# A change to a kernel

A Trainium2 kernel in raw Bass. Each change is traced through the code before it is run; then its result is given, and at the end why.

## The inputs

The reference program's inputs, by name, type and shape:

~~~text
L0_attn_X: float32 [2, 1024, 256]
L0_attn_ln_g: float32 [256]
L0_attn_ln_b: float32 [256]
L0_attn_Wq: float32 [256, 256]
L0_attn_bq: float32 [256]
L0_attn_Wk: float32 [256, 256]
L0_attn_bk: float32 [256]
L0_attn_Wv: float32 [256, 256]
L0_attn_bv: float32 [256]
L0_attn_Wo: float32 [256, 256]
L0_attn_bo: float32 [256]
L0_ffn_U: float32 [8, 256, 64]
L0_ffn_V: float32 [8, 64, 256]
L0_ffn_W1: float32 [256, 256]
L0_ffn_b1: float32 [256]
L0_ffn_W2: float32 [256, 8]
L0_ffn_b2: float32 [8]
~~~

## The kernel

This version passes the check below. Parts that the changes do not touch are left out, as marked.

~~~python
from contextlib import ExitStack
import concourse.bass as bass
from concourse import mybir
ALU = mybir.AluOpType
ACT = mybir.ActivationFunctionType
AX = mybir.AxisListType
F32 = mybir.dt.float32
BF16 = mybir.dt.bfloat16
F32R = mybir.dt.float32r
I32 = mybir.dt.int32
P = 128
HEADS = 16
DH = 16
HPG = 4
VW = 32
CHUNK = 512
TPC = CHUNK // P
LN_EPS = 1e-5
MASKED = -1e30
FLT_MAX = 3.4028235e38
RSQRT_MAGIC = float(0x5F3759DF)
DVE_RING, ACT_RING = 4, 3
STACKS = 4
PROBS = 3
TERMS, PARTS = 6, 3
ROWS = TERMS * DH
RES = 3
def max_units(tiles):
    units = []
    for t in range(tiles):
        for k0 in range(0, (t + 1) * P, CHUNK):
            w = min(CHUNK, (t + 1) * P - k0)
            n = 4 if w == P else 2 if w == 2 * P else 1
            units += [(t, k0, w, tuple(range(j, j + n)), k0 + w == (t + 1) * P) for j in range(0, HPG, n)]
    return units
def on_vector(g, unit):
    return g >= 2 and unit[4] and len(unit[3]) == 1
def block_units(tiles, g, c):
    mine = [u for u, unit in enumerate(max_units(tiles)) if unit[0] // TPC == c]
    if g == c == 0:
        mine.sort(key=lambda u: max_units(tiles)[u][3][-1] >= HPG // 2)
    return mine
def score_steps(tiles):
    return [(c, kt, max(kt * P, c * CHUNK), kt == TPC * (c + 1) - 1)
            for c in range(tiles // TPC) for kt in range(TPC * (c + 1))]
# ... lines 46 to 56 left out
    order, issued, due = [], 0, []
# ... lines 58 to 71 left out
    def target(k):
        for (k0, n0), (k1, n1) in zip(course, course[1:]):
            if k < k1:
                return n0 + (n1 - n0) * (k - k0) / (k1 - k0)
        return len(todo)
    issue_max(course[0][1])
    opening, order = order, []
# ... lines 79 to 99 left out
    for ev in order:
# ... lines 101 to 105 left out
        if pending and (ev[0] == "qk" or age > 3):
            out.append(pending)
            pending = None
        if ev[0] == "qk":
            pending, age = ("part", *ev[1:]), 0
    return out
def woven(*lists):
    at = sorted(((i + 0.5) / len(l), n, i) for n, l in enumerate(lists) for i in range(len(l)))
    return [lists[n][i] for _, n, i in at]
def program_order(batches, groups, tiles, parts):
    C = tiles // TPC
    ks, pairs = range(parts), range(0, tiles, 2)
    def chunk_tiles(c):
        return range(c * TPC, (c + 1) * TPC)
    def begin(b, c):
        return ([("xt", b, c, k) for k in ks] + [("qk", b, m, c, w) for m in ks for w in range(2)]
                + [("stack", b, 0, c)])
    def residual(b, c):
        return [("ot", b, c, k) for k in ks] + [
            ("r1", b, t) for t in pairs if t in chunk_tiles(c)] + [("ln2", b, c * TPC, TPC)]
    def mixture(b, c):
        return ([("x1t", b, c, k) for k in ks], [("h", b, c, k) for k in ks] + [("lg", b, c), ("weigh", b, c)])
    def maps(b, c):
        ts = chunk_tiles(c)
        o = [[("vx", b, t)] * (t in ts) + [("avt", b, t - 1)] * (t - 1 in ts) + [("u", b, t - 2)] * (t - 2 in ts)
             for t in range(ts[0], ts[-1] + 3)]
        return [e for part in o for e in part]
    half = len(pairs) // 2
    vs = [[("v", b, t) for t in pairs] for b in range(batches)]
    third = [[("ln3", b, c * TPC, TPC) for c in range(C)] for b in range(batches)]
    order = ([("load", 0)] + [("ln1", 0, c * TPC, TPC) for c in range(C)] + begin(0, 0) + [("stack", 0, 1, 0)]
             + begin(0, 1)[:parts] + vs[0][:2])
    for b in range(batches):
        nb = b + 1
        res = [residual(b, c) for c in range(C)]
        mix = [mixture(b, c) for c in range(C)]
        m = [maps(b, c) for c in range(C)]
        beside = {35: res[0][:parts], 36: res[0][parts:parts + 1], 37: res[0][parts + 1:-1], 38: res[0][-1:], 40: mix[0][0],
                  41: mix[0][1][:parts], 42: mix[0][1][parts:], 43: [("alpha", b, 0)] + m[0][:1], 44: m[0][1:2],
                  45: m[0][2:4], 46: m[0][4:5] + m[0][6:7], 47: m[0][5:6], 48: m[0][7:8]}
        if nb == batches:
            beside[47] = beside[47 + 1] = []
        if nb < batches:
            beside[30] = [("early", nb)]
            beside[41] = beside[41] + [("ln1", nb, 0, TPC)]
            beside[49] = [("xt", nb, 0, k) for k in ks]
            beside[43] += [("ln1", nb, TPC, TPC)]
        if b == 0:
            beside[9] = [("fold", 0)]
            for i, (name, k) in enumerate((name, k) for name in ("1", "vt") for k in ks):
                beside[24 + i] = beside.get(24 + i, []) + [("halve", 0, name, k)]
# ... lines 157 to 160 left out
            beside[k] = [("stack", b, g, c)] + beside.get(k, [])
        opening, rest = attention_order(b, groups, tiles, beside)
        qks = begin(b, 1)[parts:]
        if b == 0:
            at_split = opening.index(("split", 0, 0, 0))
            order += qks + woven(opening[:at_split], vs[0][2:3]) + [opening[at_split]] + vs[0][3:] + opening[at_split + 1:]
        else:
            order += qks[:3] + woven(qks[3:-1], before[:5], opening[:5]) + qks[-1:]
            order += woven(before[5:], opening[5:], vs[b][:1]) + third[b - 1][1:] + vs[b][1:]
        order += rest
        turned, mixed = mix[1]
        ot, (r4, r6, n) = res[1][:parts], res[1][parts:]
        if nb < batches:
            first, second = begin(nb, 0), begin(nb, 1)
            before = m[1]
            qk, (here, xt, later) = first[parts:-1], (first[-1:], second[:parts], [("stack", nb, 1, 0)])
            order += qk[:1] + ot + m[0][8:10] + [r4, r6, n] + qk[1:2] + m[0][10:11] + qk[2:3] + [("load", nb)] + turned
            order += qk[3:] + here + later + xt + mixed[:-2] + m[0][11:] + mixed[-2:] + third[b][:1] + [("alpha", b, 1)]
        else:
            order += m[0][5:6] + ot + m[0][7:8] + [r4, r6, n] + m[0][8:11] + turned + m[0][11:] + mixed
            order += [("alpha", b, 1)] + m[1][:2] + third[b][:1] + m[1][2:7] + [("ln3", b, TPC, 1)] + m[1][7:9] + [("ln3", b, TPC + 1, 1)]
            order += m[1][9:] + [("ln3", b, TPC + 2, 2)]
    return order
def block_kernel(nc, x, vecs, rows, wq, wk, wv, wo, w1, w2, vt, ut, out):
    NB, S, D = x.shape
    T = S // P
    C = S // CHUNK
    KC = D // P
    E = w2.shape[1]
    ER = vt.shape[1]
    RC = ER // P
    G = HEADS // HPG
    units, steps = max_units(T), score_steps(T)
    U, ST = len(units), len(steps)
    order = with_parts(program_order(NB, G, T, KC))
    quick = [ev for ev in order if ev == ("ln1", 0, 0, TPC) or ev[0] == "ln2"
             or ev[0] == "ln3" and ev[1] == NB - 1]
    x_v = x.rearrange("b (t p) d -> b p t d", p=P)
    out_v = out.rearrange("b (t p) d -> b p t d", p=P)
    with ExitStack() as ctx:
        def sb(name, shape, dt=F32):
            return ctx.enter_context(nc.sbuf_tensor(name, shape, dt))
        def sem(name):
            return ctx.enter_context(nc.semaphore(name))
# ... lines 205 to 207 left out
        w_1 = sb("w_1", [P, 2, KC, D], F32R)
        w_2 = sb("w_2", [P, KC, E])
        v_t = sb("v_t", [P, 2, KC, ER], F32R)
        u_t = sb("u_t", [P, RC, D])
        cols = sb("cols", [P, 5, KC])
        flat = sb("flat", [P, 2 * D + E])
        bv = sb("bv", [P, KC])
        ident = sb("ident", [P, P])
# ... lines 216 to 218 left out
        x_in = sb("x_in", [P, T, D])
        x1 = sb("x1", [P, T, D])
# ... lines 221 to 229 left out
        mres = sb("mres", [P, HPG, TPC])
        mhl = sb("mhl", [P, 2, PARTS, HPG, TPC], BF16)
        mrow = sb("mrow", [PARTS * HPG * TPC, 2, P], BF16)
        av_raw = sb("av_raw", [P, 2, CHUNK])
        rs = sb("rs", [P, TPC, HPG])
        st6 = sb("st6", [P, T, 6])
        mv = sb("mv", [P, T, 2])
        nv = sb("nv", [P, 4, TPC])
        rstd = sb("rstd", [P, T])
        eps = sb("eps", [P, 1])
        root = sb("root", [P, len(quick), 2, TPC])
        lg = sb("lg", [P, C, TPC, E])
        le = sb("le", [P, C, TPC, E])
        sm = sb("sm", [P, C, TPC])
        alpha = sb("alpha", [P, C, TPC, E])
        o_t = h_t = sb("o_t", [P, KC, CHUNK])
        x1_t = sb("x1_t", [P, 2, KC, CHUNK], F32R)
        avx = sb("avx", [P, 2, ER])
        avt = sb("avt", [P, 2, ER])
        o_sb = y = x1
# ... lines 250 to 253 left out
        xt = pr[2][:].rearrange("p (c k) s -> p c k s", c=C)
        ps = ctx.enter_context(nc.psum_tensor("ps", [P, 8, CHUNK], F32))
        values_bank = ps[:, DVE_RING + ACT_RING, :]
# ... lines 257 to 259 left out
        s_w = {n: sem(f"s_w_{n}") for n in ("qk", "v", "o", "1", "2", "vt", "ut")}
# ... lines 261 to 263 left out
        s_mask = sem("s_mask")
        s_one_minus = sem("s_one_minus")
        s_minus = sem("s_minus")
        s_ones = sem("s_ones")
        s_bo = sem("s_bo")
        s_dve = sem("s_dve")
        s_eps = sem("s_eps")
        s_variance = sem("s_variance")
        s_log = sem("s_log")
        s_root = sem("s_root")
        s_xh = sem("s_xh")
        s_act_full = sem("s_act_full")
        s_act_free = sem("s_act_free")
        s_dve_full = sem("s_dve_full")
        s_dve_free = sem("s_dve_free")
        s_weight_near = sem("s_weight_near")
        s_weight_far = sem("s_weight_far")
        s_near = sem("s_near")
        s_high = sem("s_high")
        s_mid = sem("s_mid")
# ... lines 284 to 288 left out
        s_value = sem("s_value")
        s_drain = sem("s_drain")
        s_x1 = sem("s_x1_done")
        s_logits = sem("s_logits")
        s_weighed = sem("s_weighed")
        s_y = sem("s_y")
        s_out = sem("s_out")
        def count(*kinds):
            return {ev: n + 1 for n, ev in enumerate(e for e in order if e[0] in kinds)}
        n_act = count("xt", "v", "score", "rows", "ot", "h", "avt")
        n_dve = count("qk", "fold", "max", "turn", "r1", "lg", "x1t", "vx", "u")
        n_near, n_halve, n_far = count("x1t"), count("halve"), count("far")
        n_high, n_part = count("qk"), count("part")
        n_weigh = count("weigh")
        n_variance = count("ln1", "r1", "u")
        n_root = {ev: n + 1 for n, ev in enumerate(quick)}
        def normalised(kind):
            done = [e for e in order if e[0] == kind]
            return {ev: sum(e[3] for e in done[:n + 1]) for n, ev in enumerate(done)}
        n_ln1, n_ln2, n_ln3 = normalised("ln1"), normalised("ln2"), normalised("ln3")
        n_logits = count("lg")
        n_split, n_rows = count("split"), count("rows")
        n_value, n_drain = count("value"), count("drain")
        on_diagonal = [s for s, (c, kt, q0, _) in enumerate(steps) if q0 == kt * P]
        n_causal = {ev: n + 1 for n, ev in enumerate(e for e in order if e[0] == "value" and e[3] in on_diagonal)}
        LOADS = 16 * 6
        first_unit, first_of_half = set(), {}
        for g in range(G):
            for c in range(C):
                mine = block_units(T, g, c)
                first_unit.add((g, mine[0]))
                for h in range(2):
                    u = next(u for u in mine if any(j // 2 == h for j in units[u][3]))
                    first_of_half.setdefault((g, u), []).append(h)
        def act_bank(ev):
            return ps[:, DVE_RING + (n_act[ev] - 1) % ACT_RING, :]
        def dve_bank(ev):
            return ps[:, (n_dve[ev] - 1) % DVE_RING, :]
        def probs(b, g, s):
            return pr[(n_value["value", b, g, s] - 1) % PROBS]
        def xh(b, c):
            return early_xh[c] if b else pr[0][:, 2 * c:2 * c + 2].rearrange("p h (t d) -> p (h t) d", d=D)
        def stored(b):
            return sum(ev[1] < b for ev in n_ln3)
        def part(w, c, n):
            return parts(w, c)[:, n]
        def parts(w, c):
            return qk_raw[:, w, c].bitcast(BF16).rearrange("p (n m s) -> p n m s", n=PARTS, m=KC)
        def stack_of(b, g):
            return (b * G + g) % STACKS
        def last_step(c):
            return [s for s in range(ST) if steps[s][0] == c][-1]
        def span(c):
            return slice(c * CHUNK, (c + 1) * CHUNK)
        def tile(t):
            return slice(t * P, (t + 1) * P)
        block = ctx.enter_context(nc.Block())
        @block.sync
        def _(sp):
            def weight(dst, src, name):
                sp.dma_start(dst, src.rearrange("(k p) n -> p k n", p=P)).then_inc(s_w[name], 16)
            for ev in order:
                kind, b = ev[:2]
# ... lines 352 to 409 left out
        def _(pool):
# ... lines 411 to 428 left out
            for ev in order:
# ... lines 430 to 442 left out
                if kind == "value" and ev in n_causal:
                    _, _, g, s = ev
                    q0 = steps[s][2]
                    blk = probs(b, g, s)[:, :, q0 % CHUNK:q0 % CHUNK + P]
                    pool.wait_ge(s_act_free, n_act["score", b, g, s, HPG - 1])
                    pool.affine_select(out=blk, in_=blk, compare_op=ALU.is_ge, fill=0.0, base=0,
                                       pattern=[[0, HPG], [1, P]], channel_multiplier=-1).then_inc(s_causal, 1)
        @block.scalar
        def _(act):
            nc.scalar.preload_act_table_set("natural_log_exp_and_others")
            act.wait_ge(s_one_minus, 1)
            def constant_rows(i):
                nc.scalar.activation(stk[i][ROWS:ROWS + PARTS].rearrange("p c h s -> p (c h s)").bitcast(F32),
                                     minus[ROWS:ROWS + PARTS, :].bitcast(F32).to_broadcast([PARTS, C * HPG * CHUNK // 2]),
                                     ACT.Copy).then_inc(s_minus, 1)
            constant_rows(0)
            for ev in order:
                kind, b = ev[:2]
                if ev in n_root:
                    first, second = root[:, n_root[ev] - 1, 0, :ev[3]], root[:, n_root[ev] - 1, 1, :ev[3]]
                    before = {"ln1": ev, "ln2": ("r1", b, ev[2] + ev[3] - 2), "ln3": ("u", b, ev[2] + ev[3] - 1)}[kind]
                    act.wait_ge(s_eps, 1)
                    act.wait_ge(s_variance, n_variance[before])
                    nc.scalar.activation(first, mv[:, ev[2]:ev[2] + ev[3], 1], ACT.Ln, bias=eps[:, 0:1]).then_inc(s_log, 1)
                    act.wait_ge(s_log, n_root[ev])
                    nc.scalar.activation(second, first, ACT.Exp, scale=-0.5).then_inc(s_root, 1)
                    if ev == quick[0]:
                        constant_rows(1)
                        act.wait_ge(s_cols, 16)
                if kind == "v" and b == 0 and ev[2] in (0, 2):
                    constant_rows(2 + ev[2] // 2)
                if kind == "halve":
                    _, _, name, k = ev
                    whole, split = split_weights[name]
                    act.wait_ge(s_w[name], 16)
                    nc.scalar.activation(split[:, 0, k], whole[:, k], ACT.Copy).then_inc(s_weight_near, 1)
                if kind == "x1t":
                    _, _, c, k = ev
                    act.wait_ge(s_dve_full, n_dve[ev])
                    nc.scalar.activation(x1_t[:, 0, k, :], dve_bank(ev), ACT.Copy).then_inc(s_near, 1)
                if kind in ("xt", "ot", "h"):
                    _, _, c, k = ev
                    act.wait_ge(s_act_full, n_act[ev])
                    if kind == "xt":
                        ins = nc.scalar.activation(xt[:, c, k, :], act_bank(ev), ACT.Identity,
# ... lines 488 to 490 left out
                    else:
                        ins = nc.scalar.activation(o_t[:, k, :], act_bank(ev), ACT.Copy)
                    ins.then_inc(s_act_free, 1)
                if kind == "rows":
                    _, _, g, c = ev
# ... lines 496 to 502 left out
                if kind == "v":
                    t = ev[2]
                    act.wait_ge(s_act_full, n_act[ev])
                    nc.scalar.activation(va[:, t:t + 2, :, 0:DH], act_bank(ev).rearrange("p (t h d) -> p t h d", t=2, h=HEADS),
                                         ACT.Copy).then_inc(s_act_free, 1)
                if kind == "qk":
                    _, _, m, c, w = ev
                    act.wait_ge(s_dve_full, n_dve[ev])
                    nc.scalar.activation(part(w, c, 0)[:, m], dve_bank(ev),
                                         ACT.Identity, bias=cols[:, 2 + w, m:m + 1]).then_inc(s_high, 1)
                if kind == "part":
                    _, _, m, c, w = ev
                    act.wait_ge(s_dve_free, n_dve["qk", b, m, c, w])
                    nc.scalar.activation(part(w, c, 1)[:, m], res[:, n_part[ev] % RES], ACT.Copy).then_inc(s_mid, 1)
                if kind == "score":
                    _, _, g, s, j = ev
                    c, kt, q0, _ = steps[s]
                    n = n_value["value", b, g, s]
                    if j == 0 and n > PROBS:
                        act.wait_ge(s_value, n - PROBS)
                    act.wait_ge(s_act_full, n_act[ev])
                    nc.scalar.activation(probs(b, g, s)[:, j, q0 - c * CHUNK:], act_bank(ev)[:, q0 - c * CHUNK:],
                                         ACT.Exp, scale=DH ** -0.5).then_inc(s_act_free, 1)
                if kind == "drain":
                    _, _, g, c = ev
                    act.wait_ge(s_value, n_value["value", b, g, last_step(c)])
                    n = n_drain[ev]
                    if n > 2:
                        before = [e for e in order if e[0] == "drain"][n - 3]
                        act.wait_ge(s_dve_full, n_dve["turn", *before[1:]])
                    nc.scalar.activation(av_raw[:, n % 2, :], values_bank, ACT.Copy).then_inc(s_drain, 1)
                if kind == "weigh":
                    c = ev[2]
                    act.wait_ge(s_logits, n_logits["lg", b, c])
                    nc.scalar.activation(le[:, c], lg[:, c], ACT.Exp).then_inc(s_weighed, 1)
                if kind == "avt":
                    t = ev[2]
                    act.wait_ge(s_act_full, n_act[ev])
                    if t >= 2:
                        act.wait_ge(s_dve_full, n_dve["u", b, t - 2])
                    nc.scalar.activation(avt[:, t % 2, :], act_bank(ev), ACT.Copy).then_inc(s_act_free, 1)
        @block.vector
        def _(dve):
            done = [0]
            def link(ins):
                done[0] += 1
                ins.then_inc(s_dve, 1)
                dve.wait_ge(s_dve, done[0])
            def refine_rstd(ts, ev):
                first = root[:, n_root[ev] - 1, 1, :len(ts)]
                v, t, i = (nv[:, n, :len(ts)] for n in range(3))
                span_ = slice(ts[0], ts[-1] + 1)
                link(nc.vector.tensor_scalar(v, mv[:, span_, 1], LN_EPS, None, ALU.add))
                dve.wait_ge(s_root, n_root[ev])
                link(nc.vector.tensor_tensor(t, first, first, ALU.mult))
                link(nc.vector.scalar_tensor_tensor(i, t, -0.5, v, ALU.mult, ALU.mult))
                link(nc.vector.scalar_tensor_tensor(rstd[:, span_], i, 1.5, first, ALU.add, ALU.mult))
            def make_rstd(ts):
                v, i, yy, t = (nv[:, n, :len(ts)] for n in range(4))
                span_ = slice(ts[0], ts[-1] + 1)
                link(nc.vector.tensor_scalar(v, mv[:, span_, 1], LN_EPS, None, ALU.add))
                link(nc.vector.tensor_scalar(i.bitcast(I32), v.bitcast(I32), 1, None, ALU.logical_shift_right))
                link(nc.vector.tensor_scalar(yy.bitcast(I32), i.bitcast(I32), -1.0, RSQRT_MAGIC, ALU.mult, ALU.add))
                for step in range(3):
                    link(nc.vector.tensor_tensor(t, yy, yy, ALU.mult))
                    link(nc.vector.scalar_tensor_tensor(i, t, -0.5, v, ALU.mult, ALU.mult))
                    dst = rstd[:, span_] if step == 2 else yy
                    link(nc.vector.scalar_tensor_tensor(dst, i, 1.5, yy, ALU.add, ALU.mult))
            def statistics(ts, src, ev):
                for t in ts:
                    if kind == "ln1" and b == 0 and t % 2 == 0:
                        dve.wait_ge(s_x[t // 2], 16)
                    ins = nc.vector.bn_stats(st6[:, t, :], src[:, t - ts[0], :])
                link(ins)
                for t in ts:
                    ins = nc.vector.bn_aggr(mv[:, t, :], st6[:, t, :])
                ins.then_inc(s_variance, 1)
                dve.wait_ge(s_variance, n_variance[ev])
            def normalise(ts, dst, src, sem_, ev):
                if ev in n_root:
                    refine_rstd(ts, ev)
                else:
                    make_rstd(ts)
                for t in ts:
                    nc.vector.tensor_scalar(dst[:, t - ts[0], :], src[:, t - ts[0], :], mv[:, t, 0:1], rstd[:, t:t + 1],
                                            ALU.subtract, ALU.mult).then_inc(sem_, 1)
            dve.wait_ge(s_mask, 6)
            for ev in order:
                kind, b = ev[:2]
                if kind == "ln1":
                    _, _, t, n = ev
                    if b:
                        dve.wait_ge(s_early, 16 * C * b)
                    c = t // TPC
                    src = early_x[c] if b else x_in[:, t:t + n]
                    statistics(range(t, t + n), src, ev)
                    normalise(range(t, t + n), xh(b, c), src, s_xh, ev)
                if kind == "qk":
# ... lines 601 to 607 left out
                    nc.vector.scalar_tensor_tensor(
                        res[:, n_high[ev] % RES], dve_bank(ev), cols[:, 2 + w, m:m + 1],
                        part(w, c, 0)[:, m], ALU.add, ALU.subtract).then_inc(s_dve_free, 1)
                if kind == "far":
                    _, _, name, k = ev
                    whole, split = split_weights[name]
                    dve.wait_ge(s_weight_near, n_halve["halve", *ev[1:]])
                    nc.vector.tensor_tensor(split[:, 1, k], whole[:, k], split[:, 0, k].bitcast(F32),
                                            ALU.subtract).then_inc(s_weight_far, 1)
                if kind == "x1t":
                    _, _, c, k = ev
                    dve.wait_ge(s_near, n_near[ev])
                    nc.vector.tensor_tensor(x1_t[:, 1, k, :], dve_bank(ev), x1_t[:, 0, k, :].bitcast(F32),
                                            ALU.subtract).then_inc(s_dve_free, 1)
                if kind == "fold":
                    dve.wait_ge(s_flat, 16)
                    dve.wait_ge(s_dve_full, n_dve[ev])
                    nc.vector.tensor_tensor(flat[:, D:2 * D], dve_bank(ev)[:, 0:D], flat[:, D:2 * D], ALU.add).then_inc(s_dve_free, 1)
                if kind == "max":
                    _, _, g, u = ev
                    t, k0, w, heads, _ = units[u]
                    dve.wait_ge(s_dve_full, n_dve[ev])
                    if (g, u) in first_unit and b * G + g >= 2:
                        dve.wait_ge(s_split, n_split["split", *divmod(b * G + g - 2, G), t // TPC])
                    dst = mx[:, g % 2, t // TPC, k0 // CHUNK, heads[0]:heads[-1] + 1, t % TPC]
                    if on_vector(g, units[u]):
                        nc.vector.tensor_tensor_reduce(dve_bank(ev)[:, 0:w], dve_bank(ev)[:, 0:w], causal[:, CHUNK - w:], 1.0, -FLT_MAX,
                                                       ALU.add, ALU.max, dst).then_inc(s_dve_free, 1)
                    else:
                        src = dve_bank(ev)[:, 0:len(heads) * w].rearrange("p (h k) -> p h k", k=w)
                        nc.vector.tensor_reduce(dst, src, AX.X, ALU.max).then_inc(s_dve_free, 1)
                    last_max = n_dve[ev]
                if kind == "split":
                    _, _, g, c = ev
                    dve.wait_ge(s_dve_free, last_max)
                    whole = mx[:, g % 2, c, 0]
                    if c:
                        link(nc.vector.tensor_tensor(whole, mx[:, g % 2, c, 0], mx[:, g % 2, c, 1], ALU.max))
                    if b * G + g:
                        dve.wait_ge(s_act_full, n_act["rows", *divmod(b * G + g - 1, G), c])
                    link(nc.vector.tensor_copy(mhl[:, c, 0], whole))
                    link(nc.vector.tensor_tensor(mres[:], whole, mhl[:, c, 0], ALU.subtract))
                    link(nc.vector.tensor_copy(mhl[:, c, 1], mres[:]))
                    nc.vector.tensor_tensor(mhl[:, c, 2], mres[:], mhl[:, c, 1], ALU.subtract).then_inc(s_split, 1)
                if kind == "turn":
                    _, _, g, c = ev
                    dve.wait_ge(s_dve_full, n_dve[ev])
                    if b and g == 0 and c == 0:
                        dve.wait_ge(s_out, 16 * stored(b))
                    o4 = dve_bank(ev).rearrange("p (t h v) -> p t h v", t=TPC, h=HPG)
                    link(nc.vector.reciprocal(rs[:], o4[:, :, :, DH]))
                    nc.vector.tensor_tensor(
                        o_sb[:, c * TPC:(c + 1) * TPC, g * HPG * DH:(g + 1) * HPG * DH].rearrange(
                            "p t (h d) -> p t h d", h=HPG),
                        o4[:, :, :, 0:DH], rs[:].unsqueeze(3).to_broadcast([P, TPC, HPG, DH]),
                        ALU.mult).then_inc(s_dve_free, 1)
                if kind == "r1":
                    t = ev[2]
                    dve.wait_ge(s_dve_full, n_dve[ev])
                    dve.wait_ge(s_bo, b * T + t + 2)
                    nc.vector.tensor_tensor(x_in[:, t:t + 2, :], dve_bank(ev).rearrange("p (t d) -> p t d", t=2),
                                            x_in[:, t:t + 2, :], ALU.add).then_inc(s_dve_free, 1)
                    dve.wait_ge(s_dve_free, n_dve[ev])
                    statistics((t, t + 1), x_in[:, t:t + 2], ev)
                if kind == "ln2":
                    normalise(range(ev[2], ev[2] + ev[3]), x1[:, ev[2]:ev[2] + ev[3]], x_in[:, ev[2]:ev[2] + ev[3]], s_x1, ev)
                if kind == "lg":
                    c = ev[2]
                    dve.wait_ge(s_dve_full, n_dve[ev])
                    b2 = flat[:, 2 * D:].unsqueeze(1).to_broadcast([P, TPC, E])
                    nc.vector.tensor_tensor(lg[:, c], dve_bank(ev)[:, 0:TPC * E].rearrange("p (t e) -> p t e", t=TPC), b2,
                                            ALU.add).then_inc(s_dve_free, 1)
                    dve.wait_ge(s_dve_free, n_dve[ev])
                    link(nc.vector.tensor_reduce(sm[:, c], lg[:, c], AX.X, ALU.max))
                    nc.vector.tensor_tensor(lg[:, c], lg[:, c], sm[:, c].unsqueeze(2).to_broadcast([P, TPC, E]),
                                            ALU.subtract).then_inc(s_logits, 1)
                if kind == "alpha":
                    c = ev[2]
                    dve.wait_ge(s_weighed, n_weigh["weigh", b, c])
                    link(nc.vector.tensor_reduce(sm[:, c], le[:, c], AX.X, ALU.add))
                    link(nc.vector.reciprocal(sm[:, c], sm[:, c]))
# ... lines 689 to 709 left out
        def _(pe):
            def take_act(ev):
                if n_act[ev] > ACT_RING:
                    pe.wait_ge(s_act_free, n_act[ev] - ACT_RING)
                return act_bank(ev)
            def take_dve(ev):
                if n_dve[ev] > DVE_RING:
                    pe.wait_ge(s_dve_free, n_dve[ev] - DVE_RING)
                return dve_bank(ev)
            def weights(name, b, n=16):
                if b == 0:
                    pe.wait_ge(s_w[name], n)
            def turn(bank, src, k, sem_=None, done=0):
                for i in range(TPC):
                    if sem_ is not None:
                        pe.wait_ge(sem_, done - TPC + 1 + i)
                    last = nc.tensor.transpose(bank[:, tile(i)], src[:, i, tile(k)], ident[:])
                return last
            def product(out_, lhs, rhs, n, copied=None):
                for k in range(n):
                    if copied:
                        pe.wait_ge(s_act_free, n_act[copied(k)])
                    last = nc.tensor.matmul(out_, lhs(k), rhs(k), start=(k == 0), stop=(k == n - 1))
                return last
            def part_products(out_, lhs, rhs, which, n, start=False, stop=False):
                terms = [(i, j, k) for i, j in which for k in range(n)]
                for i, j, k in terms:
                    last = nc.tensor.matmul(out_, lhs(i, k), rhs(j, k), start=start and (i, j, k) == terms[0],
                                            stop=stop and (i, j, k) == terms[-1])
                return last
            def turn_over(bank, n):
                for _ in range(n):
                    nc.tensor.matmul(bank, ident_b[:], ident_b[:].unsqueeze(1).to_broadcast([P, TPC, P]),
                                     start=True, stop=True)
# ... lines 744 to 746 left out
            for ev in order:
# ... lines 748 to 759 left out
                        by_tile = s_x1, n_ln2["ln2", b, c * TPC, TPC]
                        src = x1[:, c * TPC:(c + 1) * TPC]
                    turn(bank, src, k, *(by_tile if k == 0 else ())).then_inc(s_dve_full if kind == "x1t" else s_act_full, 1)
# ... lines 763 to 799 left out
                if kind == "rows":
                    _, _, g, c = ev
                    pe.wait_ge(s_split, n_split["split", b, g, c])
                    nc.tensor.matmul(take_act(ev)[0:PARTS * HPG * TPC, 0:P], mhl[:, c].rearrange("p a h t -> p (a h t)"),
                                     ident_b[:], start=True, stop=True).then_inc(s_act_full, 1)
                if kind == "score":
                    _, _, g, s, j = ev
                    c, kt, q0, _ = steps[s]
                    bank = take_act(ev)
                    if kt == 0 and j == 0:
                        if c and g < 2:
                            turn_over(bank, 6 if g else 13)
                        if b == c == 0:
                            pe.wait_ge(s_minus, g + 1)
                        pe.wait_ge(s_rows[c], 16 * (b * G + g + 1))
                    nc.tensor.matmul(bank[:, q0 - c * CHUNK:], stk[stack_of(b, g)][0:ROWS + PARTS, kt // TPC, j, tile(kt % TPC)],
                                     stq[stack_of(b, g)][0:ROWS + PARTS, c, j, q0 - c * CHUNK:],
                                     start=True, stop=True).then_inc(s_act_full, 1)
                if kind == "value":
                    _, _, g, s = ev
                    c, kt, q0, ends = steps[s]
                    if ev in n_causal:
                        pe.wait_ge(s_causal, n_causal[ev])
                    else:
                        pe.wait_ge(s_act_free, n_act["score", b, g, s, HPG - 1])
                    if n_value[ev] == 1:
                        pe.wait_ge(s_ones, 1)
                    if g == 0:
                        pe.wait_ge(s_act_free, n_act["v", b, kt // 2 * 2])
                    if kt == 0:
                        if n_drain["drain", b, g, c] > 1:
                            pe.wait_ge(s_drain, n_drain["drain", b, g, c] - 1)
                    for j in range(HPG):
                        last = nc.tensor.matmul(values_bank[j * VW:(j + 1) * VW, q0 - c * CHUNK:],
                                                va_rows[:, kt, (g * HPG + j) * (DH + 1):(g * HPG + j) * (DH + 1) + VW], probs(b, g, s)[:, j, q0 - c * CHUNK:],
                                                start=(kt == 0), stop=ends)
                    last.then_inc(s_value, 1)
                if kind == "turn":
                    _, _, g, c = ev
                    n = n_drain["drain", b, g, c]
                    pe.wait_ge(s_drain, n)
                    bank = take_dve(ev)
                    for i in range(TPC):
                        last = nc.tensor.transpose(bank[:, tile(i)], av_raw[:, n % 2, tile(i)], ident[:])
                    last.then_inc(s_dve_full, 1)
                if kind == "r1":
                    t = ev[2]
                    bank = take_dve(ev)
                    weights("o", b)
                    for i in range(2):
                        last = product(bank[:, i * D:(i + 1) * D], lambda k: o_t[:, k, tile((t + i) % TPC)], lambda k: w_o[:, k, :], KC,
                                       lambda k: ("ot", b, t // TPC, k))
                    last.then_inc(s_dve_full, 1)
                if kind == "h":
                    _, _, c, m = ev
                    bank = take_act(ev)
                    if b == 0:
                        pe.wait_ge(s_weight_far, n_far["far", 0, "1", KC - 1])
                    sides = lambda i, k: w_1[:, i, k, tile(m)], lambda j, k: x1_t[:, j, k, :]
                    pe.wait_ge(s_near, n_near["x1t", b, c, KC - 1])
                    part_products(bank, *sides, ((0, 0), (1, 0)), KC, start=True)
                    pe.wait_ge(s_dve_free, n_dve["x1t", b, c, KC - 1])
                    part_products(bank, *sides, ((0, 1),), KC, stop=True).then_inc(s_act_full, 1)
                if kind == "lg":
                    c = ev[2]
                    bank = take_dve(ev)
                    weights("2", b)
                    pe.wait_ge(s_act_free, n_act["h", b, c, KC - 1])
                    for i in range(TPC):
                        last = product(bank[:, i * E:(i + 1) * E], lambda k: h_t[:, k, tile(i)],
                                       lambda k: w_2[:, k, :], KC)
                    last.then_inc(s_dve_full, 1)
                if kind == "vx":
                    t = ev[2]
                    bank = take_dve(ev)
                    if b == 0:
                        pe.wait_ge(s_weight_far, n_far["far", 0, "vt", KC - 1])
                    part_products(bank, lambda i, k: x1_t[:, i, k, tile(t % TPC)], lambda j, k: v_t[:, j, k, :],
                                  ((0, 0), (0, 1), (1, 0)), KC, start=True, stop=True).then_inc(s_dve_full, 1)
# ... lines 879 to 891 left out
def kernel(**inputs):
# ... lines 893 to 897 left out
    D = x.shape[-1]
    n = D // P
    def by_pairs(v):
        return v.reshape(-1, HEADS // HPG, 2, n, DH).transpose(0, 3, 1, 2, 4).reshape(v.shape)
    def by_partition(v):
        return v.reshape(n, P).T
    vecs = np.concatenate([by_partition(v) for v in (
        a["L0_attn_ln_g"], a["L0_attn_ln_b"], by_pairs(a["L0_attn_bq"]), by_pairs(a["L0_attn_bk"]), a["L0_ffn_b1"])], axis=1)
    rows = np.concatenate([a["L0_attn_bv"], a["L0_attn_bo"], a["L0_ffn_b2"]])
    ins = {
        "x": x, "vecs": vecs, "rows": rows,
        "wq": by_pairs(a["L0_attn_Wq"]), "wk": by_pairs(a["L0_attn_Wk"]), "wv": a["L0_attn_Wv"], "wo": a["L0_attn_Wo"],
        "w1": a["L0_ffn_W1"], "w2": a["L0_ffn_W2"],
        "vt": a["L0_ffn_V"].transpose(2, 0, 1).reshape(D, -1),
        "ut": a["L0_ffn_U"].transpose(0, 2, 1).reshape(-1, D),
# ... lines 913 to 915 left out
    for name, v in ins.items():
        v = np.ascontiguousarray(v)
        arrays[f"in_{name}"] = v
        args.append(nc.dram_tensor(f"in_{name}", v.shape, mybir.dt.from_np(v.dtype), kind="ExternalInput").ap())
    out = nc.dram_tensor("out_y", x.shape, mybir.dt.from_np(x.dtype), kind="ExternalOutput").ap()
# ... lines 921 to 924 left out
~~~

## The check

Each version is built for the chip and then run in the instruction-level simulator with its race detector on. The run must end, and the outputs must be finite and agree with the reference within bounds. A version can fail by a data race, a semaphore race, a deadlock, NaN or inf, wrong values, a read of memory that it has not written, or a refusal by the build. The simulator fills memory that was never written with NaN and refuses most reads of bytes that still belong to an earlier tile. The race detector takes semaphore waits and drains, with what follows from them, as order. Queue order serves between TensorE's matmuls and transposes, except in the row-tile case below; on another engine it does not order a compute instruction's write after an earlier compute instruction's read, whatever the distance. It also counts as data races, when nothing orders them, two engines on one PSUM bank and 32-partition quadrant, reads included; two matmuls from different row tiles of one tiling mode into one bank and quadrant; and two Pool instructions in which different Q7 cores both read or both write the same 16 partitions, the cores being counted from each operand's start partition. A wait on an engine's compute instruction covers its earlier compute instructions. Most reads of SBUF or PSUM bytes last written under another tensor's name are refused, padding included.

## Change 1, to the kernel above

~~~diff
--- before.py
+++ after.py
@@ -112,6 +112,10 @@
 def woven(*lists):
     at = sorted(((i + 0.5) / len(l), n, i) for n, l in enumerate(lists) for i in range(len(l)))
     return [lists[n][i] for _, n, i in at]
+def drained_twice(b, rest, g):
+    rest = [ev for ev in rest if ev not in (("drain", b, g, 1), ("turn", b, g, 1))]
+    drain2, turn2 = ([(kind, b, p) for p in range(2)] for kind in ("drain2", "turn2"))
+    return rest + drain2, turn2
 def program_order(batches, groups, tiles, parts):
     C = tiles // TPC
     ks, pairs = range(parts), range(0, tiles, 2)
@@ -143,8 +147,6 @@
         beside = {35: res[0][:parts], 36: res[0][parts:parts + 1], 37: res[0][parts + 1:-1], 38: res[0][-1:], 40: mix[0][0],
                   41: mix[0][1][:parts], 42: mix[0][1][parts:], 43: [("alpha", b, 0)] + m[0][:1], 44: m[0][1:2],
                   45: m[0][2:4], 46: m[0][4:5] + m[0][6:7], 47: m[0][5:6], 48: m[0][7:8]}
-        if nb == batches:
-            beside[47] = beside[47 + 1] = []
         if nb < batches:
             beside[30] = [("early", nb)]
             beside[41] = beside[41] + [("ln1", nb, 0, TPC)]
@@ -167,6 +169,8 @@
         else:
             order += qks[:3] + woven(qks[3:-1], before[:5], opening[:5]) + qks[-1:]
             order += woven(before[5:], opening[5:], vs[b][:1]) + third[b - 1][1:] + vs[b][1:]
+        if nb == batches:
+            rest, turn2 = drained_twice(b, rest, groups - 1)
         order += rest
         turned, mixed = mix[1]
         ot, (r4, r6, n) = res[1][:parts], res[1][parts:]
@@ -177,8 +181,12 @@
             order += qk[:1] + ot + m[0][8:10] + [r4, r6, n] + qk[1:2] + m[0][10:11] + qk[2:3] + [("load", nb)] + turned
             order += qk[3:] + here + later + xt + mixed[:-2] + m[0][11:] + mixed[-2:] + third[b][:1] + [("alpha", b, 1)]
         else:
-            order += m[0][5:6] + ot + m[0][7:8] + [r4, r6, n] + m[0][8:11] + turned + m[0][11:] + mixed
-            order += [("alpha", b, 1)] + m[1][:2] + third[b][:1] + m[1][2:7] + [("ln3", b, TPC, 1)] + m[1][7:9] + [("ln3", b, TPC + 1, 1)]
+            ot, x1t, h, lg, weigh, alpha = ([(kind, b, p) for p in range(2)] for kind in ("ot2", "x1t2", "h2", "lg2", "weigh2", "alpha2"))
+            norm = [("ln2", b, TPC + 2 * p, 2) for p in range(2)]
+            avt2, avt3, u1, u2, u3 = m[0][7], m[0][9], m[0][8], m[0][10], m[0][11]
+            order += [*turn2, avt3, *ot, r4, u1, norm[0], r6, x1t[0], norm[1], u2, h[0], x1t[1], lg[0], weigh[0], u3, alpha[0], h[1]]
+            order += [*m[1][:1], lg[1], weigh[1], *m[1][1:2], alpha[1]]
+            order += third[b][:1] + m[1][2:7] + [("ln3", b, TPC, 1)] + m[1][7:9] + [("ln3", b, TPC + 1, 1)]
             order += m[1][9:] + [("ln3", b, TPC + 2, 2)]
     return order
 def block_kernel(nc, x, vecs, rows, wq, wk, wv, wo, w1, w2, vt, ut, out):
@@ -236,6 +244,7 @@
         mv = sb("mv", [P, T, 2])
         nv = sb("nv", [P, 4, TPC])
         rstd = sb("rstd", [P, T])
+        shift = sb("shift", [P, T])
         eps = sb("eps", [P, 1])
         root = sb("root", [P, len(quick), 2, TPC])
         lg = sb("lg", [P, C, TPC, E])
@@ -271,6 +280,7 @@
         s_variance = sem("s_variance")
         s_log = sem("s_log")
         s_root = sem("s_root")
+        s_shift = sem("s_shift")
         s_xh = sem("s_xh")
         s_act_full = sem("s_act_full")
         s_act_free = sem("s_act_free")
@@ -295,20 +305,23 @@
         s_out = sem("s_out")
         def count(*kinds):
             return {ev: n + 1 for n, ev in enumerate(e for e in order if e[0] in kinds)}
-        n_act = count("xt", "v", "score", "rows", "ot", "h", "avt")
-        n_dve = count("qk", "fold", "max", "turn", "r1", "lg", "x1t", "vx", "u")
-        n_near, n_halve, n_far = count("x1t"), count("halve"), count("far")
+        n_act = count("xt", "v", "score", "rows", "ot", "h", "avt", "ot2", "h2")
+        n_dve = count("qk", "fold", "max", "turn", "r1", "lg", "x1t", "vx", "u", "turn2", "lg2", "x1t2")
+        n_near, n_halve, n_far = count("x1t", "x1t2"), count("halve"), count("far")
         n_high, n_part = count("qk"), count("part")
-        n_weigh = count("weigh")
+        n_weigh = count("weigh", "weigh2")
         n_variance = count("ln1", "r1", "u")
         n_root = {ev: n + 1 for n, ev in enumerate(quick)}
+        shared = [ev for ev in quick if ev[1] == NB - 1 and ev[3] == 2]
+        n_shift = {ev: n + 1 for n, ev in enumerate(shared)}
         def normalised(kind):
             done = [e for e in order if e[0] == kind]
             return {ev: sum(e[3] for e in done[:n + 1]) for n, ev in enumerate(done)}
         n_ln1, n_ln2, n_ln3 = normalised("ln1"), normalised("ln2"), normalised("ln3")
-        n_logits = count("lg")
+        n_logits = count("lg", "lg2")
         n_split, n_rows = count("split"), count("rows")
-        n_value, n_drain = count("value"), count("drain")
+        n_value, n_drain = count("value"), count("drain", "drain2")
+        drains = list(n_drain)
         on_diagonal = [s for s, (c, kt, q0, _) in enumerate(steps) if q0 == kt * P]
         n_causal = {ev: n + 1 for n, ev in enumerate(e for e in order if e[0] == "value" and e[3] in on_diagonal)}
         LOADS = 16 * 6
@@ -320,6 +333,10 @@
                 for h in range(2):
                     u = next(u for u in mine if any(j // 2 == h for j in units[u][3]))
                     first_of_half.setdefault((g, u), []).append(h)
+        def turn_of(drain):
+            return (drain[0].replace("drain", "turn"), *drain[1:])
+        def pair(p):
+            return slice(2 * p * P, 2 * (p + 1) * P)
         def act_bank(ev):
             return ps[:, DVE_RING + (n_act[ev] - 1) % ACT_RING, :]
         def dve_bank(ev):
@@ -466,6 +483,11 @@
                     nc.scalar.activation(first, mv[:, ev[2]:ev[2] + ev[3], 1], ACT.Ln, bias=eps[:, 0:1]).then_inc(s_log, 1)
                     act.wait_ge(s_log, n_root[ev])
                     nc.scalar.activation(second, first, ACT.Exp, scale=-0.5).then_inc(s_root, 1)
+                    if ev in n_shift:
+                        t = ev[2] + 1
+                        src, dst, sem_ = (x_in, x1, s_x1) if kind == "ln2" else (x1, y, s_y)
+                        act.wait_ge(s_shift, n_shift[ev])
+                        nc.scalar.activation(dst[:, t, :], src[:, t, :], ACT.Identity, scale=rstd[:, t:t + 1], bias=shift[:, t:t + 1]).then_inc(sem_, 1)
                     if ev == quick[0]:
                         constant_rows(1)
                         act.wait_ge(s_cols, 16)
@@ -528,9 +550,32 @@
                     act.wait_ge(s_value, n_value["value", b, g, last_step(c)])
                     n = n_drain[ev]
                     if n > 2:
-                        before = [e for e in order if e[0] == "drain"][n - 3]
-                        act.wait_ge(s_dve_full, n_dve["turn", *before[1:]])
+                        act.wait_ge(s_dve_full, n_dve[turn_of(drains[n - 3])])
                     nc.scalar.activation(av_raw[:, n % 2, :], values_bank, ACT.Copy).then_inc(s_drain, 1)
+                if kind == "drain2":
+                    p = ev[2]
+                    act.wait_ge(s_value, n_value["value", b, G - 1, ST - 1])
+                    n = n_drain[ev]
+                    act.wait_ge(s_dve_full, n_dve[turn_of(drains[n - 3])])
+                    nc.scalar.activation(av_raw[:, n % 2, pair(p)], values_bank[:, pair(p)], ACT.Copy).then_inc(s_drain, 1)
+                if kind == "ot2":
+                    p = ev[2]
+                    act.wait_ge(s_act_full, n_act[ev])
+                    nc.scalar.activation(o_t[:, :, pair(p)], act_bank(ev).rearrange("p (k s) -> p k s", k=KC), ACT.Copy).then_inc(s_act_free, 1)
+                if kind == "x1t2":
+                    p = ev[2]
+                    act.wait_ge(s_dve_full, n_dve[ev])
+                    nc.scalar.activation(x1_t[:, 0, :, pair(p)], dve_bank(ev).rearrange("p (k s) -> p k s", k=KC), ACT.Copy).then_inc(s_near, 1)
+                if kind == "h2":
+                    p = ev[2]
+                    act.wait_ge(s_act_full, n_act[ev])
+                    for k in range(KC):
+                        ins = nc.scalar.activation(h_t[:, k, pair(p)], act_bank(ev)[:, k * 2 * P:(k + 1) * 2 * P], ACT.Relu, bias=cols[:, 4, k:k + 1])
+                    ins.then_inc(s_act_free, 1)
+                if kind == "weigh2":
+                    p = ev[2]
+                    act.wait_ge(s_logits, n_logits["lg2", b, p])
+                    nc.scalar.activation(le[:, 1, 2 * p:2 * p + 2], lg[:, 1, 2 * p:2 * p + 2], ACT.Exp).then_inc(s_weighed, 1)
                 if kind == "weigh":
                     c = ev[2]
                     act.wait_ge(s_logits, n_logits["lg", b, c])
@@ -583,10 +628,12 @@
                     refine_rstd(ts, ev)
                 else:
                     make_rstd(ts)
-                for t in ts:
+                if ev in n_shift:
+                    t = ts[-1]
+                    nc.vector.scalar_tensor_tensor(shift[:, t:t + 1], mv[:, t, 0:1], -1.0, rstd[:, t:t + 1], ALU.mult, ALU.mult).then_inc(s_shift, 1)
+                for t in ts[:1] if ev in n_shift else ts:
                     nc.vector.tensor_scalar(dst[:, t - ts[0], :], src[:, t - ts[0], :], mv[:, t, 0:1], rstd[:, t:t + 1],
                                             ALU.subtract, ALU.mult).then_inc(sem_, 1)
-            dve.wait_ge(s_mask, 6)
             for ev in order:
                 kind, b = ev[:2]
                 if kind == "ln1":
@@ -631,6 +678,7 @@
                         dve.wait_ge(s_split, n_split["split", *divmod(b * G + g - 2, G), t // TPC])
                     dst = mx[:, g % 2, t // TPC, k0 // CHUNK, heads[0]:heads[-1] + 1, t % TPC]
                     if on_vector(g, units[u]):
+                        dve.wait_ge(s_mask, 6)
                         nc.vector.tensor_tensor_reduce(dve_bank(ev)[:, 0:w], dve_bank(ev)[:, 0:w], causal[:, CHUNK - w:], 1.0, -FLT_MAX,
                                                        ALU.add, ALU.max, dst).then_inc(s_dve_free, 1)
                     else:
@@ -661,6 +709,36 @@
                             "p t (h d) -> p t h d", h=HPG),
                         o4[:, :, :, 0:DH], rs[:].unsqueeze(3).to_broadcast([P, TPC, HPG, DH]),
                         ALU.mult).then_inc(s_dve_free, 1)
+                if kind == "turn2":
+                    p = ev[2]
+                    dve.wait_ge(s_dve_full, n_dve[ev])
+                    o4 = dve_bank(ev)[:, 0:2 * P].rearrange("p (t h v) -> p t h v", t=2, h=HPG)
+                    inverse = rs[:, 2 * p:2 * p + 2]
+                    link(nc.vector.reciprocal(inverse, o4[:, :, :, DH]))
+                    nc.vector.tensor_tensor(
+                        o_sb[:, TPC + 2 * p:TPC + 2 * p + 2, (G - 1) * HPG * DH:].rearrange("p t (h d) -> p t h d", h=HPG),
+                        o4[:, :, :, 0:DH], inverse.unsqueeze(3).to_broadcast([P, 2, HPG, DH]), ALU.mult).then_inc(s_dve_free, 1)
+                if kind == "x1t2":
+                    p = ev[2]
+                    dve.wait_ge(s_near, n_near[ev])
+                    nc.vector.tensor_tensor(x1_t[:, 1, :, pair(p)], dve_bank(ev).rearrange("p (k s) -> p k s", k=KC),
+                                            x1_t[:, 0, :, pair(p)].bitcast(F32), ALU.subtract).then_inc(s_dve_free, 1)
+                if kind == "lg2":
+                    p = ev[2]
+                    mine, largest = lg[:, 1, 2 * p:2 * p + 2], sm[:, 1, 2 * p:2 * p + 2]
+                    dve.wait_ge(s_dve_full, n_dve[ev])
+                    nc.vector.tensor_tensor(mine, dve_bank(ev)[:, 0:2 * E].rearrange("p (t e) -> p t e", t=2),
+                                            flat[:, 2 * D:].unsqueeze(1).to_broadcast([P, 2, E]), ALU.add).then_inc(s_dve_free, 1)
+                    dve.wait_ge(s_dve_free, n_dve[ev])
+                    link(nc.vector.tensor_reduce(largest, mine, AX.X, ALU.max))
+                    nc.vector.tensor_tensor(mine, mine, largest.unsqueeze(2).to_broadcast([P, 2, E]), ALU.subtract).then_inc(s_logits, 1)
+                if kind == "alpha2":
+                    p = ev[2]
+                    mine, total = le[:, 1, 2 * p:2 * p + 2], sm[:, 1, 2 * p:2 * p + 2]
+                    dve.wait_ge(s_weighed, n_weigh["weigh2", b, p])
+                    link(nc.vector.tensor_reduce(total, mine, AX.X, ALU.add))
+                    link(nc.vector.reciprocal(total, total))
+                    link(nc.vector.tensor_tensor(alpha[:, 1, 2 * p:2 * p + 2], mine, total.unsqueeze(2).to_broadcast([P, 2, E]), ALU.mult))
                 if kind == "r1":
                     t = ev[2]
                     dve.wait_ge(s_dve_full, n_dve[ev])
@@ -827,8 +905,9 @@
                     if g == 0:
                         pe.wait_ge(s_act_free, n_act["v", b, kt // 2 * 2])
                     if kt == 0:
-                        if n_drain["drain", b, g, c] > 1:
-                            pe.wait_ge(s_drain, n_drain["drain", b, g, c] - 1)
+                        n = n_drain.get(("drain", b, g, c)) or n_drain["drain2", b, 0]
+                        if n > 1:
+                            pe.wait_ge(s_drain, n - 1)
                     for j in range(HPG):
                         last = nc.tensor.matmul(values_bank[j * VW:(j + 1) * VW, q0 - c * CHUNK:],
                                                 va_rows[:, kt, (g * HPG + j) * (DH + 1):(g * HPG + j) * (DH + 1) + VW], probs(b, g, s)[:, j, q0 - c * CHUNK:],
@@ -842,13 +921,48 @@
                     for i in range(TPC):
                         last = nc.tensor.transpose(bank[:, tile(i)], av_raw[:, n % 2, tile(i)], ident[:])
                     last.then_inc(s_dve_full, 1)
+                if kind == "turn2":
+                    p = ev[2]
+                    n = n_drain["drain2", b, p]
+                    pe.wait_ge(s_drain, n)
+                    bank = take_dve(ev)
+                    for i in range(2):
+                        last = nc.tensor.transpose(bank[:, tile(i)], av_raw[:, n % 2, tile(2 * p + i)], ident[:])
+                    last.then_inc(s_dve_full, 1)
+                if kind in ("ot2", "x1t2"):
+                    p = ev[2]
+                    bank = take_act(ev) if kind == "ot2" else take_dve(ev)
+                    if kind == "ot2":
+                        pe.wait_ge(s_dve_free, n_dve["turn2", b, p])
+                    else:
+                        pe.wait_ge(s_x1, n_ln2["ln2", b, TPC + 2 * p, 2])
+                    for k in range(KC):
+                        for i in range(2):
+                            last = nc.tensor.transpose(bank[:, tile(2 * k + i)], x1[:, TPC + 2 * p + i, tile(k)], ident[:])
+                    last.then_inc(s_act_full if kind == "ot2" else s_dve_full, 1)
+                if kind == "h2":
+                    p = ev[2]
+                    bank = take_act(ev)
+                    pe.wait_ge(s_near, n_near["x1t2", b, p])
+                    pe.wait_ge(s_dve_free, n_dve["x1t2", b, p])
+                    for m in range(KC):
+                        last = part_products(bank[:, m * 2 * P:(m + 1) * 2 * P], lambda i, k: w_1[:, i, k, tile(m)],
+                                             lambda j, k: x1_t[:, j, k, pair(p)], ((0, 0), (1, 0), (0, 1)), KC, start=True, stop=True)
+                    last.then_inc(s_act_full, 1)
+                if kind == "lg2":
+                    p = ev[2]
+                    bank = take_dve(ev)
+                    pe.wait_ge(s_act_free, n_act["h2", b, p])
+                    for i in range(2):
+                        last = product(bank[:, i * E:(i + 1) * E], lambda k: h_t[:, k, tile(2 * p + i)], lambda k: w_2[:, k, :], KC)
+                    last.then_inc(s_dve_full, 1)
                 if kind == "r1":
                     t = ev[2]
                     bank = take_dve(ev)
                     weights("o", b)
                     for i in range(2):
                         last = product(bank[:, i * D:(i + 1) * D], lambda k: o_t[:, k, tile((t + i) % TPC)], lambda k: w_o[:, k, :], KC,
-                                       lambda k: ("ot", b, t // TPC, k))
+                                       lambda k: ("ot2", b, t % TPC // 2) if ("ot2", b, 0) in n_act and t >= TPC else ("ot", b, t // TPC, k))
                     last.then_inc(s_dve_full, 1)
                 if kind == "h":
                     _, _, c, m = ev
~~~

### Trace

1. Hunks in order.
- `drained_twice`: drops the last group's chunk-1 `drain`/`turn`, appends two `drain2`, returns two `turn2`.
- `beside[47]`, `beside[48]` are no longer emptied for the last batch.
- The last batch calls `drained_twice`.
- The tail order is rewritten by pairs: `ot2`, `x1t2`, `h2`, `lg2`, `weigh2`, `alpha2`, two `ln2` of width 2.
- New `shift` [P, T] and `s_shift`.
- Counters take the new kinds; `shared`, `n_shift`, `drains`, `turn_of`, `pair` are added.
- ScalarE: normalises tile `ev[2]+1` of shared events, incrementing `s_x1` or `s_y`; new handlers on `av_raw`, `o_t`/`h_t`, `x1_t`, `le`.
- VectorE: writes `shift`, normalises only `ts[:1]`; the `s_mask` wait moves; new handlers on `rs`, `o_sb`, `x1_t`, `lg`, `sm`, `alpha`.
- TensorE: the `value` wait on `s_drain`, new handlers, the `r1` `copied` lambda.

2. Sizes. HEADS·DH gives D = 256, KC = 2. The unpacking `(r4, r6, n)` fits TPC = 4; `range(2)` chunks give C = 2, T = 8. `maps(b, 0)` lists vx0, vx1, avt0, vx2, avt1, u0, vx3, avt2, u1, avt3, u2, u3. Index 5 is u0, 7 avt2, 8 u1, 9 avt3, 10 u2, 11 u3, matching the new names. With `beside[47]` = u0 and `beside[48]` = avt2 restored, each appears once.

3. Which events are shared? `quick` holds every `ln2` and the last batch's `ln3`; `shared` keeps those with `ev[3] == 2`: `("ln2", b, 4, 2)`, `("ln2", b, 6, 2)`, `("ln3", b, 6, 2)`. `n_shift` is 1, 2, 3. `before` gives `("r1", b, 4)`, `("r1", b, 6)`, `("u", b, 7)`, all keys of `n_variance`.

4. Is `shift` ordered? VectorE writes `shift[:, t]` after the linked `refine_rstd` and increments `s_shift`. ScalarE does `act.wait_ge(s_shift, n_shift[ev])` before reading `rstd`, `shift` and `x_in[:, 5]`. The VectorE instruction waited on follows `r1`'s write of `x_in`, so the source is covered. VectorE waits `s_root`, which ScalarE increments before its `s_shift` wait, so no cycle forms. Column 7 is written twice (ln2, then ln3); the ScalarE read in ln2 precedes the ln3 `s_root` increment that VectorE waits on.

5. Who increments `s_x1` now? Let K be the count after `("ln2", b, 0, 4)`. For norm[0], VectorE writes `x1[:, 4]` with `.then_inc(sem_, 1)` and ScalarE writes `x1[:, 5]` with `.then_inc(sem_, 1)`. `n_ln2` gives K+2 for norm[0] and K+4 for norm[1]. Before the change only VectorE raised this semaphore in the printed lines.

6. Can `pe.wait_ge(s_x1, n_ln2["ln2", b, TPC + 2 * p, 2])` for p = 0, value K+2, be met by another pair of increments? The order is r4, u1, norm[0], r6, x1t[0], norm[1]. The later increments are VectorE's tile 6 and ScalarE's tile 7.
- VectorE queue: ln2(4), r1(6), x1t2(0), ln2(6). `x1t2` has `dve.wait_ge(s_near, n_near[ev])`; ScalarE raises `s_near` after `act.wait_ge(s_dve_full, n_dve[ev])`, which TensorE raises after the wait in question.
- ScalarE queue: ln2(4), x1t2(0), ln2(6), behind the same `s_dve_full` wait.
Both later increments follow the wait, so K+2 consists of tiles 4 and 5 alone.

7. p = 1 waits K+4, the final total: all four increments are needed. The two increments of each pair are unordered with each other, but each wait takes their full sum. A wait at K+1 or K+3 would be ambiguous: on `s_x1`, `turn` waits `done - TPC + 1 + i` only for `x1t`, and for the last batch only chunk 0 remains, at values up to K from VectorE alone.

8. `s_y`. Let Y be the count before the last event. `("ln3", b, 6, 2)` brings tile 6 from VectorE and tile 7 from ScalarE, reaching Y+2. Both follow the earlier VectorE increments, ScalarE's through `s_shift`. The store's wait is in the left-out SP lines; `n_ln3` and `stored` count per event, and the printed lines show no wait at Y+1. ScalarE works in place on `x1[:, 7]` (`y = x1`), and VectorE touches only tile 6.

9. Drains. Let n be the number of `drain2(0)`, n+1 that of `drain2(1)`. They write `av_raw[:, n % 2, 0:256]` and `av_raw[:, (n+1) % 2, 256:512]`. `turn2` reads `av_raw[:, n % 2, tile(2 * p + i)]` with its own n after `s_drain` ≥ n, the same columns. The overwrite waits on `turn_of(drains[n - 3])`: drains n−2 and n−1, plain drains whose turns remain. Whether turn n−1 precedes the end of `rest` lies in left-out `attention_order`. The last group's `value` at kt = 0 waits `s_drain` ≥ n−1, as before. No `value` follows, so only ScalarE touches `values_bank`.

10. Ring counts. Each new `n_act` kind gives one `s_act_full` and one `s_act_free`; `h2` increments on its last activation, which covers the first. `turn2`, `lg2`, `x1t2` give one `s_dve_full` and one `s_dve_free` each. In `x1t2`, VectorE reads the bank after `s_near`, so after ScalarE's read. `h2` opens and closes one group per m in turn on columns 0:256 and 256:512; the Trainium skill, "PSUM — Partial Sum Buffer", states that a first matmul clears bits, not data, so the finished first half stays.

11. Is `o_t`/`h_t` overwritten under a reader? TensorE order: turn2 ×2, avt3, ot2(0), ot2(1), r4, u1, r6, x1t2(0), u2, h2(0), x1t2(1), lg2(0), u3, h2(1), vx4, lg2(1). ScalarE `ot2` waits on a TensorE instruction later than chunk 0's `lg`. `h2(0)` writes columns 0:256 after a TensorE instruction that follows r4; `h2(1)` follows r6. `r1` waits `s_act_free` for `ot2` index `t % 4 // 2`, 0 and 1, and reads those columns.

12. Is `x1[:, 4:8]` overwritten under `ot2`'s transposes? VectorE ln2(4) follows `r1(4)`'s wait on `s_dve_full`, after both `ot2`. ScalarE inherits that through `s_variance`. `ot2(p)` waits `s_dve_free` for `turn2(p)`, which covers earlier turns.

13. `x1_t`. `x1t2(0)` overwrites columns 0:256; chunk 0's last reader, vx3 in `beside[46]`, is earlier on TensorE than the instruction waited on. vx4 reads pair 0 after `h2(0)`'s waits; vx6 and vx7 follow `h2(1)`'s waits. The `vx` VectorE handler that reads `alpha` is left out; alpha[0] precedes vx4 and alpha[1] precedes vx6, each ending in `link`.

14. `rs`: `turn2(0)` writes `rs[:, 0:2]`, last read by the multiply of the previous `turn`, same engine. Is that write after read ordered? The last chunk-1 `value` steps and `max`-free stretch lie between; a linked or waited VectorE instruction after that turn covers it, such as `beside` events 43 to 48 (`alpha`, `u0`), whose placement is left out. `turn2(1)` uses `rs[:, 2:4]`, disjoint from `turn2(0)`, which is what the split slices are for. `sm[:, 1]` and `lg[:, 1]` slices are disjoint per pair and chained by `s_logits`, `s_weighed`.

15. The removed `dve.wait_ge(s_mask, 6)` returns before the read of `causal`. What else the six increments cover is in left-out Pool lines; the printed VectorE code reads no other mask. ScalarE's Copy and Exp, and its Identity and Relu with [P, 1] pointers, are forms legal for the engine, and `shift` adds 32 bytes per partition.

16. Weighing. No printed line leads to a failure. The riskiest new element is `s_x1` and `s_y` raised by two engines; for `s_x1` the waits at K+2 and K+4 are closed by `dve.wait_ge(s_near, n_near[ev])` and by the final total. The remaining exposure is a semaphore race on `s_y` in the unseen store wait, then the moved `s_mask` wait. The forecast is a pass.

Verdict before the run: it passes the check (chance of passing: 66 in 100).

### Result

The version deadlocked.

~~~text
DeadlockException: Deadlock detected!
simulate(): machine quiescent with 24 timeline(s) still parked — deadlock:
  Core 0: ACT waits for PE, PE waits for ACT.
  Core 0: ACT is stuck at I-1812 (Activation, kernel.py:588): s_dve_full (Sem130) is 374 and must be >= 376. PE I-6600 (Matmult, kernel.py:810) would add 1, but comes 3 instructions after I-6594, where PE is stuck; 16 more instructions would add to it.
  Core 0: PE is stuck at I-6594 (Matmult, kernel.py:810): s_act_free (Sem129) is 439 and must be >= 441. ACT I-1812 (Activation, kernel.py:588) would add 1, but ACT is stuck at it; 8 more instructions would add to it.
  Core 0: PL is stuck at I-6772 (EventSemaphore, just afte
~~~

## Trying a fix

ScalarE is parked on `s_dve_full`, 374 against 376, at an instruction that would raise `s_act_free`. Only `avt` fits both: `act.wait_ge(s_dve_full, n_dve["u", b, t - 2])`. For `avt3` that is `u1`, which reads the slot being overwritten. The rewritten tail lists `avt3, *ot, r4, u1`, so `r4` is 375 and `u1` is 376. TensorE is parked at 439 against 441: `avt3` is 440 and `ot2` of pair 0 is 441, which the first product of `r4` needs. Thus `avt3` waits for `u1`, `u1` is queued behind `r4`, and `r4` waits for `ot2`, queued behind `avt3`. The message is cut after this cycle. The repair puts `avt3` behind `u1`; moving it alone keeps VectorE's order. Every other printed `avt` from tile 2 on already follows its `u`.

~~~diff
--- before.py
+++ after.py
@@ -185,5 +185,5 @@
             norm = [("ln2", b, TPC + 2 * p, 2) for p in range(2)]
             avt2, avt3, u1, u2, u3 = m[0][7], m[0][9], m[0][8], m[0][10], m[0][11]
-            order += [*turn2, avt3, *ot, r4, u1, norm[0], r6, x1t[0], norm[1], u2, h[0], x1t[1], lg[0], weigh[0], u3, alpha[0], h[1]]
+            order += [*turn2, *ot, r4, u1, avt3, norm[0], r6, x1t[0], norm[1], u2, h[0], x1t[1], lg[0], weigh[0], u3, alpha[0], h[1]]
             order += [*m[1][:1], lg[1], weigh[1], *m[1][1:2], alpha[1]]
             order += third[b][:1] + m[1][2:7] + [("ln3", b, TPC, 1)] + m[1][7:9] + [("ln3", b, TPC + 1, 1)]
~~~

ScalarE now copies both `ot2` banks before `avt3`, so `r4` and then `u1` can issue, and `u1` satisfies the wait of `avt3`. `u3` still follows `avt3`, and the ring counts are derived from `order`. The move adds no buffer. What remains is a fault the deadlock hid in the later tail, chiefly the left-out store wait on `s_y`, now raised by two engines. A pass is more likely than not. Chance of passing: 76 in 100.

The patched version passed the check.

The run confirms that putting `avt3` behind `u1` breaks the cycle, and that nothing the deadlock hid fails the check; the patched version was not run on a chip. This cures the fault: every wait stays, and the pairs are untouched. It gives up `avt3` as work between `turn2` and `ot2`. Moving `u1` ahead of `avt3` there would also end this cycle, but part of `u1`'s handler is left out. That `u1` reads the slot rests on left-out lines too.

## Why change 1 failed

The rule comes from the code: `("avt", b, t)` may not stand before `("u", b, t - 2)` in `order` when a TensorE wait on a later ScalarE event lies between them. The original kernel has the same wait in `avt`, and `m[0][8:11]` and `m[0][8:10]` kept `u1` ahead of `avt3`.

The cycle is made of the kernel's own semaphore waits and holds on every schedule, so a chip would hang too (not run).

The trace in hindsight. No step visited the ScalarE `avt` handler. Step 2 listed index 8 as u1 and 9 as avt3, but checked only that "each appears once", not that the new order reversed them. Step 11 wrote out "avt3, ot2(0), ot2(1), r4, u1", yet asked only about overwrites of `o_t`.

It was assumed that moved events with unchanged handlers still had waits that could be met.

Step 16's "No printed line leads to a failure" is false. The exposures it named, the two-engine increments of `s_x1` and `s_y` and the moved `s_mask` wait, all stand in the patched version, where the check did not object.

To carry over. When a change reorders a shared event list that every engine walks, reread each moved event's handler, including unchanged ones, and look for a wait that names an event later in the list than the one being handled. For such a wait, follow the producing engine's queue up to that event and see whether a wait on it points back.
